# A change to a kernel

A Trainium2 kernel in Tile for eight cores. Each change is traced through the code before it is run; then its result is given, and at the end why.

## The inputs

From the reference program:

~~~python
kernel_name = 'mk_adj_resnorm_d2_adj_r2_54c998'
~~~

The reference program's inputs, by name, type and shape, before any split over the cores:

~~~text
x: bfloat16 [8, 2048, 128]
adj: bfloat16 [8, 2048, 2048]
L0_gnn_W: bfloat16 [128, 128]
L0_gnn_a: bfloat16 [128, 1]
L0_gnn_ln_g: bfloat16 [128]
L0_gnn_ln_b: bfloat16 [128]
L0_gnn_W1: bfloat16 [128, 128]
L0_gnn_b1: bfloat16 [128]
L0_gnn_W2: bfloat16 [128, 128]
L0_gnn_b2: bfloat16 [128]
L0_gnn_W3: bfloat16 [128, 128]
L0_gnn_b3: bfloat16 [128]
L1_gnn_W_proj: bfloat16 [128, 128]
L1_gnn_a_w: bfloat16 [1, 65]
L1_gnn_bias: bfloat16 [128]
~~~

## The kernel

This version passes the check below.

~~~python
import concourse.bass as bass
from concourse import mybir
from concourse.bass import MemoryType
from concourse.masks import make_identity
BF = mybir.dt.bfloat16
F32 = mybir.dt.float32
A = mybir.AluOpType
AF = mybir.ActivationFunctionType
AX = mybir.AxisListType
N = 2048
F = 128
NT = 16
H = 4
CT = 8
EPS = 1e-5
def input_shard_spec():
    b = ("core_a", "core_b", "hbm")
    return {"x": (b, None, None), "adj": (b, None, None)}
def kernel(tc, ins, outs):
    nc = tc.nc
    V, S, G, T = nc.vector, nc.scalar, nc.gpsimd, nc.tensor
    x = ins["x"][0]
    adj = ins["adj"][0]
    out = outs[0]
    nc.scalar.preload_act_table_set("natural_log_exp_and_others")
    import contextlib
    from collections import deque
    ET = mybir.EngineType
    with contextlib.ExitStack() as st:
        const = st.enter_context(tc.tile_pool(name="const", bufs=1))
        zp = st.enter_context(tc.tile_pool(name="zp", bufs=1, space=MemoryType.PSUM))
        ap_ = st.enter_context(tc.tile_pool(name="ap", bufs=1, space=MemoryType.PSUM))
        strm = st.enter_context(tc.tile_pool(name="strm", bufs=2))
        pc0 = st.enter_context(tc.tile_pool(name="pc0", bufs=1))
        wk = st.enter_context(tc.tile_pool(name="wk", bufs=1))
        dram = st.enter_context(tc.tile_pool(name="dram", bufs=1, space=MemoryType.DRAM))
        l0cm = tc.tile_pool(name="l0", bufs=1)
        l0 = l0cm.__enter__()
        def zt(k, shape, dt):
            return zp.tile(shape, dt, name=f"z{k}", tag=f"z{k}")
        def acct(shape, dt):
            return ap_.tile(shape, dt, name="acc", tag="acc")
        ms = tc.manual_schedule(engines={ET.PE, ET.Activation, ET.DVE, ET.Pool, ET.SP})
        st.enter_context(ms)
        def load(name, ap, shape, pool=const, eng=nc.scalar):
            t = pool.tile(shape, BF, name=name)
            eng.dma_start(out=t[:], in_=ap)
            return t
        aw = ins["L1_gnn_a_w"]
        xs = l0.tile([128, NT, F], BF, name="xs")
        blk = l0.tile([128, NT, 64], BF, name="blk")
        xsrc = x.rearrange("(t p) f -> p t f", p=128)
        nc.sync.dma_start(out=xs[:, 0:8], in_=xsrc[:, 0:8])
        W_ = load("W_", ins["L0_gnn_W"][:, :], [128, 128], l0)
        a_ = load("a_", ins["L0_gnn_a"][:, :], [128, 1], l0)
        weh = load("weh", aw[0, 64:65].partition_broadcast(128), [128, 1], l0)
        for hf in range(2):
            src = bass.AP(adj.tensor, adj.offset + hf * (64 * N + 64), [[N, 64], [128 * N + 128, NT], [1, 64]])
            nc.sync.dma_start(out=blk[64 * hf:64 * hf + 64], in_=src)
        nc.sync.dma_start(out=xs[:, 8:16], in_=xsrc[:, 8:16])
        ads = {}
        def adload(i):
            ads[i] = strm.tile([128, N], BF, name="ad", tag="ad", bufs=2)
            nc.sync.dma_start(out=ads[i][:], in_=adj[i * 128:(i + 1) * 128, :])
        adload(0)
        W1 = load("W1", ins["L0_gnn_W1"][:, :], [128, 128], l0)
        W2 = load("W2", ins["L0_gnn_W2"][:, :], [128, 128], l0)
        W3 = load("W3", ins["L0_gnn_W3"][:, :], [128, 128], l0)
        adload(1)
        idt = const.tile([128, 128], BF, name="idt")
        make_identity(nc, idt[:])
        Wp = load("Wp", ins["L1_gnn_W_proj"][:, :], [128, 128], l0, nc.gpsimd)
        wlr = l0.tile([128, 2], BF, name="wlr")
        for k in range(2):
            nc.gpsimd.dma_start(out=wlr[:, k:k + 1], in_=bass.AP(aw[0, 0:64].tensor, aw[0, 0:64].offset + 32 * k, [[0, 4], [1, 32], [1, 1]]))
        b1h = load("b1h", ins["L0_gnn_b1"][:].unsqueeze(1), [128, 1], l0, nc.gpsimd)
        b2h = load("b2h", ins["L0_gnn_b2"][:].unsqueeze(1), [128, 1], l0, nc.gpsimd)
        b3r = load("b3r", ins["L0_gnn_b3"][:].unsqueeze(0), [1, 128], l0, nc.gpsimd)
        lnb = load("lnb", ins["L0_gnn_ln_b"][:].partition_broadcast(128), [128, 128], l0, nc.gpsimd)
        lng = load("lng", ins["L0_gnn_ln_g"][:].partition_broadcast(128), [128, 128], l0, nc.gpsimd)
        bia = load("bia", ins["L1_gnn_bias"][:].partition_broadcast(128), [128, 128], const, nc.gpsimd)
        LR = l0.tile([128, 8], BF, name="LR")
        V.memset(LR[:], 0.0)
        ones1 = const.tile([1, 128], BF, name="ones1")
        V.memset(ones1[:], 1.0)
        zero = const.tile([128, 264], BF, name="zero")
        V.memset(zero[:], 0.0)
        epsc = const.tile([128, 1], F32, name="epsc")
        V.memset(epsc[:], EPS)
        w08 = const.tile([128, 1], F32, name="w08")
        w02 = const.tile([128, 1], F32, name="w02")
        wpen = const.tile([128, 1], F32, name="wpen")
        HT = 8
        Pbs = [l0.tile([128, HT, 128], BF, name=f"Pb{k}") for k in range(2)]
        V.memset(Pbs[0][:], 0.0)
        V.memset(Pbs[1][:], 0.0)
        warm = zt(0, [128, 1024], F32)
        for k in range(24):
            T.matmul(warm[:, (k % 2) * 512:(k % 2) * 512 + 264], zero[:, 0:128], zero[:], start=True, stop=True)
        x1 = const.tile([128, NT, F], BF, name="x1")
        g = const.tile([128, NT, H, 33], BF, name="g")
        g2 = const.tile([128, NT, H, 33], BF, name="g2")
        cc = const.tile([128, NT, H], F32, name="cc")
        ncc = const.tile([128, NT, H], F32, name="ncc")
        el = const.tile([128, NT, H], F32, name="el")
        U = [pc0.tile([128, N], BF, name=f"U{i}") for i in range(CT)]
        AT = [None, None]
        AT[0] = pc0.tile([128, NT, 1024], BF, name="AT0")
        def prep_u(i):
            S.activation(U[i][:], ads[i][:], AF.Exp, scale=w08[:, 0:1])
        adm = {}
        def prep_m(i, eng):
            pen = strm.tile([128, N], BF, name="pen", tag="pen", bufs=2)
            V.tensor_scalar(pen[:], ads[i][:], 1e-5, wpen[:, 0:1], A.is_le, A.mult)
            eng.tensor_tensor(pen[:], ads[i][:], pen[:], A.add)
            adm[i] = pen
        def prep_t(i, k):
            c, t = divmod(i, CT)
            pt = zt(k, [128, NT, 128], BF)
            for j in range(NT):
                T.transpose(pt[:, j, :], adm[i][:, j * 128:(j + 1) * 128], idt[:])
            S.activation(AT[c][:, :, t * 128:(t + 1) * 128], pt[:], AF.Exp, scale=w02[:, 0:1])
        def rstd_of(mv, nt, pool, nm):
            lnv = pool.tile([128, nt], F32, name=nm + "l", tag=nm + "l")
            S.activation(lnv[:], mv[:, :, 1], AF.Ln, bias=epsc[:, 0:1])
            r = pool.tile([128, nt], F32, name=nm + "r", tag=nm + "r")
            S.activation(r[:], lnv[:], AF.Exp, scale=-0.5)
            return r
        b1 = const.tile([128, 1], F32, name="b1")
        b2 = const.tile([128, 1], F32, name="b2")
        WT = l0.tile([128, 128], BF, name="WT")
        WpT = l0.tile([128, 128], BF, name="WpT")
        sm = l0.tile([128, 16], BF, name="sm")
        xb = l0.tile([128, NT, F], BF, name="xb")
        def setup_a():
            V.tensor_scalar(w08[:], weh[:], 0.8, None, A.mult)
            V.tensor_scalar(w02[:], weh[:], 0.2, None, A.mult)
            V.tensor_scalar(wpen[:], weh[:], -1e36, None, A.mult)
            wT_ps = zt(2, [128, 128], BF)
            T.transpose(wT_ps[:], W_[:], idt[:])
            V.tensor_copy(WT[:], wT_ps[:])
            sm_ps = zt(2, [128, 16], F32)
            T.matmul(sm_ps[:, 0:1], WT[:], a_[:], start=True, stop=True)
            V.tensor_copy(sm[:, 0:1], sm_ps[:, 0:1])
        def setup_b():
            V.tensor_copy(b1[:], b1h[:])
            V.tensor_copy(b2[:], b2h[:])
            for h in range(H):
                q = slice(32 * h, 32 * h + 32)
                V.tensor_copy(LR[q, h:h + 5:4], wlr[q, :])
            wpT_ps = zt(2, [128, 128], BF)
            T.transpose(wpT_ps[:], Wp[:], idt[:])
            V.tensor_copy(WpT[:], wpT_ps[:])
            sm_ps = zt(2, [128, 16], F32)
            T.matmul(sm_ps[:, 1:9], Wp[:], LR[:], start=True, stop=True)
            V.tensor_copy(sm[:, 1:9], sm_ps[:, 1:9])
        def l0_half(hv):
            t0 = hv * HT
            ts = slice(t0, t0 + HT)
            def lt(shape, dt, nm):
                return l0.tile(shape, dt, name=f"{nm}_{hv}")
            xT_ps = zt(hv, [128, HT, 128], BF)
            for t in range(HT):
                T.transpose(xT_ps[:, t, :], xs[:, t0 + t, :], idt[:])
            xT = lt([128, HT, 128], BF, "xT")
            V.tensor_copy(xT[:], xT_ps[:])
            yield
            e_ps = acct([128, 1024], F32)
            for t in range(HT):
                T.matmul(e_ps[:, t:t + 1], xT[:, t, :], sm[:, 0:1], start=True, stop=True)
            e = lt([128, HT], F32, "e")
            e0 = lt([128, HT], F32, "e0")
            V.tensor_copy(e0[:], e_ps[:, 0:HT])
            V.scalar_tensor_tensor(e[:], e0[:], 0.2, e0[:], A.mult, A.max)
            wh_ps = zt(hv, [128, HT, 128], F32)
            for t in range(HT):
                T.matmul(wh_ps[:, t, :], xT[:, t, :], W_[:], start=True, stop=True)
            Wh = lt([128, HT, 128], BF, "Wh")
            S.activation(Wh[:], wh_ps[:], AF.Copy)
            yield
            lg = lt([128, HT, 64], F32, "lg")
            V.tensor_tensor(lg[:], blk[:, ts, :], e[:].unsqueeze(2).to_broadcast([128, HT, 64]), A.mult)
            mx = lt([128, HT], F32, "mx")
            V.tensor_reduce(mx[:], lg[:], AX.X, A.max)
            V.tensor_tensor(lg[:], lg[:], mx[:].unsqueeze(2).to_broadcast([128, HT, 64]), A.subtract)
            pe = lt([128, HT, 64], BF, "pe")
            S.activation(pe[:], lg[:], AF.Exp)
            yield
            sme = lt([128, HT], F32, "sme")
            V.tensor_reduce(sme[:], pe[:], AX.X, A.add)
            rs = lt([128, HT], F32, "rs")
            V.reciprocal(rs[:], sme[:])
            Pb = Pbs[hv]
            for hf in range(2):
                q = slice(64 * hf, 64 * hf + 64)
                V.tensor_tensor(Pb[q, :, q], pe[q], rs[q].unsqueeze(2).to_broadcast([64, HT, 64]), A.mult)
            PT_ps = zt(hv, [128, HT, 128], BF)
            for t in range(HT):
                T.transpose(PT_ps[:, t, :], Pb[:, t, :], idt[:])
            yield
            PT = lt([128, HT, 128], BF, "PT")
            V.tensor_copy(PT[:], PT_ps[:])
            oT_ps = zt(hv, [128, HT, 128], F32)
            for t in range(HT):
                T.matmul(oT_ps[:, t, :], Wh[:, t, :], PT[:, t, :], start=True, stop=True)
            oT = lt([128, 1024], BF, "oT")
            S.activation(oT[:], oT_ps[:].rearrange("p a b -> p (a b)"), AF.Copy)
            yield
            prev = oT
            for nm, W, b in (("y1", W1, b1), ("y2", W2, b2)):
                yp = zt(hv, [128, 1024], F32)
                for k in range(2):
                    T.matmul(yp[:, k * 512:(k + 1) * 512], W[:], prev[:, k * 512:(k + 1) * 512], start=True, stop=True)
                y = lt([128, 1024], BF, nm)
                S.activation(y[:], yp[:], AF.Identity, bias=b[:, 0:1])
                yield
                y01 = l0.tile([128, 1024], BF, name="y01", tag="y01", bufs=2)
                V.tensor_scalar(y01[:], y[:], 0.01, None, A.mult)
                V.tensor_tensor(y[:], y[:], y01[:], A.max)
                prev = y
            zz = zt(hv, [128, HT, 128], F32)
            for t in range(HT):
                T.matmul(zz[:, t, :], PT[:, t, :], Wh[:, t, :], start=True, stop=False)
                T.matmul(zz[:, t, :], ones1[:], b3r[:], start=False, stop=False)
                T.matmul(zz[:, t, :], prev[:, t * 128:(t + 1) * 128], W3[:], start=False, stop=True)
            yield
            st6 = lt([128, HT, 6], F32, "st6")
            mv = lt([128, HT, 2], F32, "mv")
            for t in range(HT):
                V.bn_stats(st6[:, t, :], zz[:, t, :])
            for t in range(HT):
                V.bn_aggr(mv[:, t, :], st6[:, t, :])
            r = rstd_of(mv, HT, l0, f"ra{hv}")
            yield
            zn = lt([128, HT, 128], BF, "zn")
            for t in range(HT):
                V.tensor_scalar(zn[:, t, :], zz[:, t, :], mv[:, t, 0:1], r[:, t:t + 1], A.subtract, A.mult)
            V.tensor_tensor(zn[:], zn[:], lng[:].unsqueeze(1).to_broadcast([128, HT, 128]), A.mult)
            V.tensor_tensor(zn[:], zn[:], xb[:, ts, :], A.add)
            yield
            st6 = lt([128, HT, 6], F32, "st6b")
            mv = lt([128, HT, 2], F32, "mvb")
            for t in range(HT):
                V.bn_stats(st6[:, t, :], zn[:, t, :])
            for t in range(HT):
                V.bn_aggr(mv[:, t, :], st6[:, t, :])
            r = rstd_of(mv, HT, l0, f"rb{hv}")
            yield
            for t in range(HT):
                V.tensor_scalar(x1[:, t0 + t, :], zn[:, t, :], mv[:, t, 0:1], r[:, t:t + 1], A.subtract, A.mult)
            xT_ps = zt(hv, [128, HT, 128], BF)
            for t in range(HT):
                T.transpose(xT_ps[:, t, :], x1[:, t0 + t, :], idt[:])
            yield
            x1T = lt([128, HT, 128], BF, "x1T")
            V.tensor_copy(x1T[:], xT_ps[:])
            s_ps = acct([128, 1024], F32)
            for t in range(HT):
                T.matmul(s_ps[:, t * 8:t * 8 + 8], x1T[:, t, :], sm[:, 1:9], start=True, stop=True)
            sv = s_ps[:, 0:HT * 8].rearrange("p (t k) -> p t k", k=8)
            h_ps = zt(hv, [128, HT, H, 32], F32)
            for t in range(HT):
                T.matmul(h_ps[:, t].rearrange("p h d -> p (h d)"), x1T[:, t, :], WpT[:], start=True, stop=True)
            S.activation(el[:, ts, :], sv[:, :, 0:4], AF.Exp, scale=0.8)
            es = lt([128, HT, H], F32, "es")
            S.activation(es[:], sv[:, :, 4:8], AF.Exp)
            S.activation(cc[:, ts, :], sv[:, :, 4:8], AF.Exp, scale=-0.8)
            es2 = lt([128, HT, H], F32, "es2")
            S.activation(es2[:], sv[:, :, 4:8], AF.Exp, scale=0.2)
            yield
            if hv == 0:
                mkD(0, 0)
            V.tensor_scalar(ncc[:, ts, :], cc[:, ts, :], -1.0, None, A.mult)
            V.tensor_copy(g[:, ts, :, 32], es[:])
            V.tensor_copy(g2[:, ts, :, 32], es2[:])
            V.tensor_tensor(g[:, ts, :, 0:32], h_ps[:], es[:].unsqueeze(3).to_broadcast([128, HT, H, 32]), A.mult)
            V.tensor_tensor(g2[:, ts, :, 0:32], h_ps[:], es2[:].unsqueeze(3).to_broadcast([128, HT, H, 32]), A.mult)
        Ds = {}
        def mkD(c, pr, part=None):
            if part is None:
                part = range(CT)
            if (c, pr) not in Ds:
                Ds[c, pr] = wk.tile([128, CT, 2, 128], BF, name="D", tag="D", bufs=2)
            for t in part:
                for hh in range(2):
                    h = pr * 2 + hh
                    V.tensor_scalar(Ds[c, pr][:, t, hh, :], idt[:], el[:, c * CT + t, h:h + 1], None, A.mult)
        gens = [l0_half(0), l0_half(1)]
        def L(hv):
            return lambda: next(gens[hv], None)
        def M(i, eng):
            return lambda: prep_m(i, eng)
        def PU(i):
            return lambda: prep_u(i)
        def PT_(i):
            return lambda: prep_t(i, 2)
        def AL(i):
            return lambda: adload(i)
        def XB():
            G.tensor_tensor(xb[:], xs[:], lnb[:].unsqueeze(1).to_broadcast([128, NT, F]), A.add)
        a, b = L(0), L(1)
        for f in (setup_a, a, PU(0), M(0, G), a, b, setup_b, a, PU(1), M(1, G), b, PT_(0), AL(2), a, b,
                  a, PT_(1), AL(3), PU(2), M(2, G), b, XB, a, b, a, PU(3), PT_(2), AL(4), M(3, G), b, a,
                  b, PU(4), PT_(3), AL(5), M(4, V), a, b, a, PU(5), PT_(4), AL(6), M(5, G), b, a,
                  PU(6), PT_(5), AL(7), M(6, V), b, a, b, a, PU(7), PT_(6), M(7, V), b, a, PT_(7), a, b, b, b, b):
            f()
        for gn in gens:
            assert next(gn, "x") == "x"
        l0cm.__exit__(None, None, None)
        pc1 = st.enter_context(tc.tile_pool(name="pc1", bufs=1))
        U += [pc1.tile([128, N], BF, name=f"U{i}") for i in range(CT, NT)]
        AT[1] = pc1.tile([128, NT, 1024], BF, name="AT1")
        KJ = {0: "PA", 1: "DD"}
        PATJ = ["DD", "PA", "PP", "DD", "PA", "PA", "DD", "PA", "PP", "DD", "PA", "DD", "PA", "PA", "DD", "DD"]
        LAG = {"D": 2, "A": 3, "P": 5}
        rot = [0]
        side = deque()
        ags = {}
        def epi_steps(c):
            ag = ags[c]
            xc = x1[:, c * CT:(c + 1) * CT, :]
            y = wk.tile([128, CT, F], BF, name="y", tag="y", bufs=1)
            st6 = wk.tile([128, CT, 6], F32, name="fst", tag="fst")
            mv = wk.tile([128, CT, 2], F32, name="fmv", tag="fmv")
            V.tensor_tensor(y[:], ag[:], xc, A.add)
            yield
            V.tensor_tensor(y[:], y[:], bia[:].unsqueeze(1).to_broadcast([128, CT, F]), A.add)
            yield
            V.tensor_scalar(ag[:], y[:], 0.5, None, A.mult)
            V.tensor_tensor(y[:], y[:], ag[:], A.max)
            yield
            V.tensor_tensor(y[:], y[:], xc, A.add)
            yield
            for t in range(CT):
                V.bn_stats(st6[:, t, :], y[:, t, :])
                V.bn_aggr(mv[:, t, :], st6[:, t, :])
                if t % 2:
                    yield
            r = rstd_of(mv, CT, wk, "rf")
            yield
            o = wk.tile([128, CT, F], BF, name="o", tag="o", bufs=1)
            for t in range(CT):
                V.tensor_scalar(o[:, t, :], y[:, t, :], mv[:, t, 0:1], r[:, t:t + 1], A.subtract, A.mult)
                if t % 4 == 3:
                    yield
            sd = dram.tile([128, CT * F], BF, name=f"sd{c}")
            nc.sync.dma_start(out=sd[:], in_=o[:].rearrange("p t f -> p (t f)"))
            rv = dram.tile([8, 128, CT * F], BF, name=f"rv{c}")
            with tc.collective(replica_groups=[list(range(8))], shared_outs=[rv[:]], sems=1) as cl:
                (recv,) = cl.sems
                inc = cl.remote_dma_broadcast_einops(rv[:], sd[:], remote_sem=recv, repeat="R p f -> S R p f")
                cl.wait_inc(recv, inc, acquire=[rv[:]])
            for r8 in range(8):
                nc.sync.dma_start(
                    out=out[r8, c * 1024:(c + 1) * 1024, :].rearrange("(t p) f -> p t f", p=128),
                    in_=rv[r8].rearrange("p (t f) -> p t f", t=CT))
        def gen_side(gn):
            def f():
                if next(gn, "x") != "x":
                    side.appendleft(f)
            return f
        accs = {}
        def evac(stg):
            c, pr = stg
            acc = accs[stg]
            if pr == 0:
                ags[c] = wk.tile([128, CT, F], BF, name="ag", tag="ag", bufs=1)
            ag = ags[c]
            for b in range(2):
                av = acc[:, b, 0:264].rearrange("p (t h d) -> p t h d", t=4, h=2)
                rd = wk.tile([128, 4, 2], F32, name="rd", tag="rd", bufs=2)
                V.reciprocal(rd[:], av[:, :, :, 32])
                V.tensor_tensor(ag[:, b * 4:b * 4 + 4, pr * 64:pr * 64 + 64].rearrange("p t (h d) -> p t h d", h=2),
                                av[:, :, :, 0:32], rd[:].unsqueeze(3).to_broadcast([128, 4, 2, 32]), A.mult)
            if pr == 1:
                side.append(gen_side(epi_steps(c)))
        def agg(u):
            c, pr, j, hh, kd, E, kj = u
            stg = (c, pr)
            h = pr * 2 + hh
            if stg not in accs:
                accs[stg] = acct([128, 2, 512], F32)
                for b in range(2):
                    T.matmul(accs[stg][:, b, 0:264], zero[:, 0:128], zero[:], start=True, stop=False)
            acc = accs[stg]
            at = AT[c][:, j, :]
            if hh == 0 and kj != "DD":
                for t in range(CT):
                    o = (t % 4) * 66
                    T.matmul(acc[:, t // 4, o:o + 66], at[:, t * 128:(t + 1) * 128],
                             g2[:, j, pr * 2:pr * 2 + 2, :].rearrange("p h d -> p (h d)"),
                             start=False, stop=False, skip_group_check=True)
            for t in range(CT):
                o = (t % 4) * 66 + hh * 33
                T.matmul(acc[:, t // 4, o:o + 33], E[:, t * 128:(t + 1) * 128], g[:, j, h, :],
                         start=False, stop=False, skip_group_check=True)
        def closestage(stg):
            for b in range(2):
                T.matmul(accs[stg][:, b, 0:264], zero[:, 0:128], zero[:], start=False, stop=True)
            evac(stg)
        units = []
        for c in range(2):
            for pr in range(2):
                for j in range(NT):
                    for hh in range(2):
                        units.append((c, pr, j, hh, PATJ[j][hh], PATJ[j]))
        total = len(units)
        left = {}
        for u in units:
            left[u[0:2]] = left.get(u[0:2], 0) + 1
        pend = []
        order = [(c, pr) for c in range(2) for pr in range(2)]
        cur = 0
        hold = -1
        laterTT = []
        prepq = deque()
        for i in range(CT, NT):
            prepq.append(("m", i))
            prepq.append(("u", i))
            prepq.append(("t", i))
        n = 0
        adload(CT)
        adload(CT + 1)
        while n < total or pend or side or cur < 4:
            if n < total:
                c, pr, j, hh, kd, kj = units[n]
                h = pr * 2 + hh
                if (c, pr) not in Ds:
                    mkD(c, pr)
                z = zt(rot[0] % 3, [128, 1024], F32)
                rot[0] += 1
                for t in range(CT):
                    T.matmul(z[:, t * 128:(t + 1) * 128], U[c * CT + t][:, j * 128:(j + 1) * 128],
                             Ds[c, pr][:, t, hh, :], start=True, stop=True)
                E = wk.tile([128, 1024], BF, name="E", tag="E", bufs=7)
                at = AT[c][:, j, :]
                if kd == "D":
                    V.scalar_tensor_tensor(E[:], z[:], cc[:, j, h:h + 1], at, A.max, A.mult)
                else:
                    R = wk.tile([128, 1024], BF, name="R", tag="R", bufs=4)
                    S.activation(R[:], z[:], AF.Relu, bias=ncc[:, j, h:h + 1])
                    if kd == "P":
                        G.tensor_tensor(E[:], R[:], at, A.mult)
                    else:
                        laterTT.append((n + 1, E, R, at))
                pend.append((n + LAG[kd], (c, pr, j, hh, kd, E, kj)))
                if c == 0 and n >= 2 and (n % 5) in (2, 3, 4) and prepq:
                    while prepq:
                        k, i = prepq.popleft()
                        if k == "m":
                            prep_m(i, V)
                        elif k == "u":
                            prep_u(i)
                            if i + 2 < NT:
                                adload(i + 2)
                        else:
                            prep_t(i, rot[0] % 3)
                            rot[0] += 1
                        break
                if c == 0 and n == 30:
                    mkD(0, 1)
                if c == 0 and n == 60:
                    mkD(1, 0)
            for e in [e for e in laterTT if e[0] <= n]:
                V.tensor_tensor(e[1][:], e[2][:], e[3], A.mult)
                laterTT.remove(e)
            if side:
                side.popleft()()
            if n >= hold and cur < 4:
                due = [p for p in pend if p[0] <= n and p[1][0:2] == order[cur]]
                due.sort(key=lambda p: p[0])
                for p in due:
                    agg(p[1])
                    pend.remove(p)
                    left[order[cur]] -= 1
                if left[order[cur]] == 0:
                    closestage(order[cur])
                    cur += 1
                    hold = n + 2
            n += 1
~~~

## The check

Each version is built for the chip and then run in the instruction-level simulator with its race detector on. The run must end, and the outputs must be finite and agree with the reference within bounds. A version can fail by a data race, a semaphore race, a deadlock, NaN or inf, wrong values, a read of memory that it has not written, or a refusal by the build. The simulator fills memory that was never written with NaN and refuses most reads of bytes that still belong to an earlier tile. Tile gives a tile its slot at its first write; tiles of one tag take their slots in the order in which the code first writes them, while other ready work may be reordered; a deadlock over slots is found when the kernel is built. The race detector takes semaphore waits and drains, with what follows from them, as order. Queue order serves between TensorE's matmuls and transposes, except in the row-tile case below; on another engine it does not order a compute instruction's write after an earlier compute instruction's read, whatever the distance. It also counts as data races, when nothing orders them, two engines on one PSUM bank and 32-partition quadrant, reads included; two matmuls from different row tiles of one tiling mode into one bank and quadrant; and two Pool instructions in which different Q7 cores both read or both write the same 16 partitions, the cores being counted from each operand's start partition. A wait on an engine's compute instruction covers its earlier compute instructions. Most reads of SBUF or PSUM bytes last written under another tensor's name are refused, padding included.

## Change 1, to the kernel above

~~~diff
--- before.py
+++ after.py
@@ -102,24 +102,28 @@
         g2 = const.tile([128, NT, H, 33], BF, name="g2")
         cc = const.tile([128, NT, H], F32, name="cc")
         ncc = const.tile([128, NT, H], F32, name="ncc")
-        el = const.tile([128, NT, H], F32, name="el")
+        el = const.tile([128, NT, H], BF, name="el")
         U = [pc0.tile([128, N], BF, name=f"U{i}") for i in range(CT)]
         AT = [None, None]
         AT[0] = pc0.tile([128, NT, 1024], BF, name="AT0")
-        def prep_u(i):
-            S.activation(U[i][:], ads[i][:], AF.Exp, scale=w08[:, 0:1])
+        def prep_u(i, k):
+            q = slice(k * 1024, k * 1024 + 1024)
+            S.activation(U[i][:, q], ads[i][:, q], AF.Exp, scale=w08[:, 0:1])
         adm = {}
-        def prep_m(i, eng):
+        def prep_m(i):
             pen = strm.tile([128, N], BF, name="pen", tag="pen", bufs=2)
             V.tensor_scalar(pen[:], ads[i][:], 1e-5, wpen[:, 0:1], A.is_le, A.mult)
-            eng.tensor_tensor(pen[:], ads[i][:], pen[:], A.add)
+            nc.gpsimd.dma_start(out=pen[:], in_=adj[i * 128:(i + 1) * 128, :], accum_op=A.add)
             adm[i] = pen
+        pts = {}
         def prep_t(i, k):
+            pts[i] = zt(k, [128, NT, 128], BF)
+            for j in range(NT):
+                T.transpose(pts[i][:, j, :], adm[i][:, j * 128:(j + 1) * 128], idt[:])
+        def prep_x(i, k):
             c, t = divmod(i, CT)
-            pt = zt(k, [128, NT, 128], BF)
-            for j in range(NT):
-                T.transpose(pt[:, j, :], adm[i][:, j * 128:(j + 1) * 128], idt[:])
-            S.activation(AT[c][:, :, t * 128:(t + 1) * 128], pt[:], AF.Exp, scale=w02[:, 0:1])
+            q = slice(k * 8, k * 8 + 8)
+            S.activation(AT[c][:, q, t * 128:(t + 1) * 128], pts[i][:, q, :], AF.Exp, scale=w02[:, 0:1])
         def rstd_of(mv, nt, pool, nm):
             lnv = pool.tile([128, nt], F32, name=nm + "l", tag=nm + "l")
             S.activation(lnv[:], mv[:, :, 1], AF.Ln, bias=epsc[:, 0:1])
@@ -148,10 +152,10 @@
             for h in range(H):
                 q = slice(32 * h, 32 * h + 32)
                 V.tensor_copy(LR[q, h:h + 5:4], wlr[q, :])
-            wpT_ps = zt(2, [128, 128], BF)
+            wpT_ps = acct([128, 128], BF)
             T.transpose(wpT_ps[:], Wp[:], idt[:])
             V.tensor_copy(WpT[:], wpT_ps[:])
-            sm_ps = zt(2, [128, 16], F32)
+            sm_ps = acct([128, 16], F32)
             T.matmul(sm_ps[:, 1:9], Wp[:], LR[:], start=True, stop=True)
             V.tensor_copy(sm[:, 1:9], sm_ps[:, 1:9])
         def l0_half(hv):
@@ -233,8 +237,8 @@
             r = rstd_of(mv, HT, l0, f"ra{hv}")
             yield
             zn = lt([128, HT, 128], BF, "zn")
-            for t in range(HT):
-                V.tensor_scalar(zn[:, t, :], zz[:, t, :], mv[:, t, 0:1], r[:, t:t + 1], A.subtract, A.mult)
+            V.tensor_tensor(zn[:], zz[:], mv[:, :, 0].unsqueeze(2).to_broadcast([128, HT, 128]), A.subtract)
+            V.tensor_tensor(zn[:], zn[:], r[:].unsqueeze(2).to_broadcast([128, HT, 128]), A.mult)
             V.tensor_tensor(zn[:], zn[:], lng[:].unsqueeze(1).to_broadcast([128, HT, 128]), A.mult)
             V.tensor_tensor(zn[:], zn[:], xb[:, ts, :], A.add)
             yield
@@ -246,8 +250,8 @@
                 V.bn_aggr(mv[:, t, :], st6[:, t, :])
             r = rstd_of(mv, HT, l0, f"rb{hv}")
             yield
-            for t in range(HT):
-                V.tensor_scalar(x1[:, t0 + t, :], zn[:, t, :], mv[:, t, 0:1], r[:, t:t + 1], A.subtract, A.mult)
+            V.tensor_tensor(zn[:], zn[:], mv[:, :, 0].unsqueeze(2).to_broadcast([128, HT, 128]), A.subtract)
+            V.tensor_tensor(x1[:, ts, :], zn[:], r[:].unsqueeze(2).to_broadcast([128, HT, 128]), A.mult)
             xT_ps = zt(hv, [128, HT, 128], BF)
             for t in range(HT):
                 T.transpose(xT_ps[:, t, :], x1[:, t0 + t, :], idt[:])
@@ -282,27 +286,38 @@
             if (c, pr) not in Ds:
                 Ds[c, pr] = wk.tile([128, CT, 2, 128], BF, name="D", tag="D", bufs=2)
             for t in part:
-                for hh in range(2):
-                    h = pr * 2 + hh
-                    V.tensor_scalar(Ds[c, pr][:, t, hh, :], idt[:], el[:, c * CT + t, h:h + 1], None, A.mult)
+                pass
+            V.tensor_tensor(Ds[c, pr][:], idt[:].unsqueeze(1).unsqueeze(1).to_broadcast([128, CT, 2, 128]),
+                            el[:, c * CT:c * CT + CT, pr * 2:pr * 2 + 2].unsqueeze(3).to_broadcast([128, CT, 2, 128]), A.mult)
         gens = [l0_half(0), l0_half(1)]
         def L(hv):
             return lambda: next(gens[hv], None)
-        def M(i, eng):
-            return lambda: prep_m(i, eng)
-        def PU(i):
-            return lambda: prep_u(i)
-        def PT_(i):
-            return lambda: prep_t(i, 2)
-        def AL(i):
-            return lambda: adload(i)
         def XB():
             G.tensor_tensor(xb[:], xs[:], lnb[:].unsqueeze(1).to_broadcast([128, NT, F]), A.add)
+        pieces = deque()
+        for i in range(CT):
+            pieces.extend([("u", i, 0), ("u", i, 1), ("x", i, 0), ("x", i, 1)])
+        def pp(cnt):
+            def f():
+                for _ in range(cnt):
+                    if not pieces:
+                        return
+                    k, i, q = pieces.popleft()
+                    if k == "u":
+                        if q == 0:
+                            prep_m(i)
+                        else:
+                            prep_t(i, 2)
+                        prep_u(i, q)
+                        if q == 1 and i + 2 < CT:
+                            adload(i + 2)
+                    else:
+                        prep_x(i, q)
+            return f
         a, b = L(0), L(1)
-        for f in (setup_a, a, PU(0), M(0, G), a, b, setup_b, a, PU(1), M(1, G), b, PT_(0), AL(2), a, b,
-                  a, PT_(1), AL(3), PU(2), M(2, G), b, XB, a, b, a, PU(3), PT_(2), AL(4), M(3, G), b, a,
-                  b, PU(4), PT_(3), AL(5), M(4, V), a, b, a, PU(5), PT_(4), AL(6), M(5, G), b, a,
-                  PU(6), PT_(5), AL(7), M(6, V), b, a, b, a, PU(7), PT_(6), M(7, V), b, a, PT_(7), a, b, b, b, b):
+        P1, P2, P3 = pp(1), pp(2), pp(3)
+        for f in (setup_a, a, P1, a, b, P1, setup_b, a, b, P1, XB, a, b, P1, a, b, P1, a, b, P1, a, b, P2, a, b,
+                  P3, a, b, P3, a, b, P3, a, b, P3, a, b, P3, a, P3, b, a, P3, b, P3, a, b, b, b, b, pp(32)):
             f()
         for gn in gens:
             assert next(gn, "x") == "x"
@@ -310,8 +325,18 @@
         pc1 = st.enter_context(tc.tile_pool(name="pc1", bufs=1))
         U += [pc1.tile([128, N], BF, name=f"U{i}") for i in range(CT, NT)]
         AT[1] = pc1.tile([128, NT, 1024], BF, name="AT1")
-        KJ = {0: "PA", 1: "DD"}
-        PATJ = ["DD", "PA", "PP", "DD", "PA", "PA", "DD", "PA", "PP", "DD", "PA", "DD", "PA", "PA", "DD", "DD"]
+        SEQ = [list("DPDA" * 4 + "PADPDA" + "PADPDA" + "DPDA"), list("DPDAPA" * 4 + "DPDA" + "DPDA")]
+        def stage_units(c, pr):
+            us, js, open_ = [], iter(range(NT)), {}
+            for k in SEQ[c]:
+                cl = "D" if k == "D" else "R"
+                if cl in open_:
+                    us.append((c, pr, open_.pop(cl), 1, k, cl))
+                else:
+                    open_[cl] = next(js)
+                    us.append((c, pr, open_[cl], 0, k, cl))
+            assert not open_ and len(us) == 32
+            return us
         LAG = {"D": 2, "A": 3, "P": 5}
         rot = [0]
         side = deque()
@@ -384,7 +409,7 @@
                     T.matmul(accs[stg][:, b, 0:264], zero[:, 0:128], zero[:], start=True, stop=False)
             acc = accs[stg]
             at = AT[c][:, j, :]
-            if hh == 0 and kj != "DD":
+            if hh == 0 and kj != "D":
                 for t in range(CT):
                     o = (t % 4) * 66
                     T.matmul(acc[:, t // 4, o:o + 66], at[:, t * 128:(t + 1) * 128],
@@ -401,9 +426,7 @@
         units = []
         for c in range(2):
             for pr in range(2):
-                for j in range(NT):
-                    for hh in range(2):
-                        units.append((c, pr, j, hh, PATJ[j][hh], PATJ[j]))
+                units += stage_units(c, pr)
         total = len(units)
         left = {}
         for u in units:
@@ -415,9 +438,7 @@
         laterTT = []
         prepq = deque()
         for i in range(CT, NT):
-            prepq.append(("m", i))
-            prepq.append(("u", i))
-            prepq.append(("t", i))
+            prepq.extend([("u", i, 0), ("u", i, 1), ("x", i, 0)])
         n = 0
         adload(CT)
         adload(CT + 1)
@@ -444,19 +465,19 @@
                     else:
                         laterTT.append((n + 1, E, R, at))
                 pend.append((n + LAG[kd], (c, pr, j, hh, kd, E, kj)))
-                if c == 0 and n >= 2 and (n % 5) in (2, 3, 4) and prepq:
-                    while prepq:
-                        k, i = prepq.popleft()
-                        if k == "m":
-                            prep_m(i, V)
-                        elif k == "u":
-                            prep_u(i)
-                            if i + 2 < NT:
-                                adload(i + 2)
-                        else:
-                            prep_t(i, rot[0] % 3)
-                            rot[0] += 1
-                        break
+                while c == 0 and prepq and (25 - len(prepq)) * 5 <= (n - 2) * 2:
+                    k, i, q = prepq.popleft()
+                    if k == "u":
+                        if q == 0:
+                            prep_m(i)
+                        prep_u(i, q)
+                        if q == 1 and i + 2 < NT:
+                            adload(i + 2)
+                    else:
+                        prep_t(i, rot[0] % 3)
+                        rot[0] += 1
+                        prep_x(i, 0)
+                        prep_x(i, 1)
                 if c == 0 and n == 30:
                     mkD(0, 1)
                 if c == 0 and n == 60:
~~~

### Trace

1. Hunks in order.
- `el` becomes BF.
- `prep_u` writes half of `U[i]` per call.
- `prep_m` replaces the second add by a Pool-queue accumulating DMA into `pen`.
- `prep_t` is split: transposes into `pts[i]`, then `prep_x` per half.
- `setup_b` moves two PSUM tiles from tag z2 to tag acc.
- The two normalisations in `l0_half` become broadcast `tensor_tensor` ops.
- `mkD` becomes one broadcast `tensor_tensor`.
- The setup schedule becomes the `pieces` deque with P1/P2/P3.
- `PATJ` becomes `SEQ` and `stage_units`, and `agg` tests `kj != "D"`.
- The main-loop `prepq` pacing changes.

2. `el` in BF. The only reader is `mkD`. Its product `idt*el` was already stored in a BF tile `D`, and `idt` is 0 or 1. The old diagonal was an F32 value rounded to BF on output; the new one is rounded at the activation. The stored value is the same.

3. Is the new `mkD` operand legal? The output is [128,8,2,128]. `idt` has two step-0 dimensions, and `el[:, c*8:c*8+8, pr*2:pr*2+2]` has steps 4, 1, 0. That is three free dimensions, the same rank as the kept `g[:, ts, :, 0:32]` product. All operands are in SBUF from partition 0. With `for t in part: pass`, `part` is ignored, and no caller passes one. The call inside `l0_half(0)` for (0,0) reads `el[:, 0:8]`, written one step earlier. The call at n=30 also reads 0:8, and the one at n=60 reads 8:16, written in half 1. D has two slots: (1,0) at n=60 needs D(0,0), last read at n=31; (1,1) at n=96 needs D(0,1), last read at n=63.

4. Accumulating DMA: `nc.gpsimd.dma_start(out=pen[:], in_=adj[...], accum_op=A.add)`. The Trainium skill's DMA page ties per-element accumulate to SWDGE, and this is the Pool queue. Both sides are BF, so there is no cast. A row has 2048 elements, which equals the trn2 CCE maximum, not more. The page warns that another access of the same bytes beside an accumulate can lose data. Here V writes `pen` first, the DMA writes the same tile, and T reads it. These are write-after-write and read-after-write on a tracked tile, so waits are inserted. No second DMA targets that slot until pen(i+2), whose first write waits for the transposes of pen(i). The values are adj+0 or adj-1e36*w, as before. Whether the builder has some dtype check for BF accumulate is not shown.

5. `ads` slots (two). In (u,i,0) V and S read `ads[i]`; in (u,i,1) S reads the second half, and `adload(i+2)` follows. All readers are emitted before the slot is reused. In setup, i+2<8 stops at 7; 8 and 9 are loaded before the main loop, and (u,8,1) loads 10. The DMA source is DRAM `adj`, so it holds no `ads` slot.

6. z2 in setup. `setup_a` uses z2 twice, with each tile read by V. Pieces run u0,u1,x0,x1 for each i. `pts[0]` is allocated in (u,0,1), read in (x,0,0) and (x,0,1); `pts[1]` comes in (u,1,1), after both. Could `setup_b`, which runs between (u,0,1) and (x,0,0), deadlock on z2? It would if it still used z2, since `pts[0]` is then live; its tiles are now `acct(...)`, which closes this.

7. The acc tag. The order is e_ps(0) in a's second step, then wpT_ps and sm_ps in `setup_b`, then e_ps(1) in b's second step. Each is fully read in the step that writes it. b1 is needed in step 6 and b2 in step 7, after `setup_b`.

8. PSUM halves: `q = slice(k*8, k*8+8)` is 8*128*2 = 2048 bytes, exactly one bank. S reading the first half does not meet T in that bank, because the eight transposes precede it by dependency.

9. Generator counts. `l0_half` has 13 yields, so 14 calls finish it. The list gives a eight calls and b seven on its first line, and the second line with its trailing `b, b, b, b` carries both to 14 or more. Extra calls return None. XB is emitted after a's third step, while `xb` is read in step 10. The P1, P2 and P3 calls pop 6 + 2 + 24 = all 32 pieces before `l0cm.__exit__`, and `pp(32)` finds none left.

10. Normalisation. `zz` (PSUM F32) minus broadcast `mv[:, :, 0]` goes to BF `zn`, then is multiplied by `r`. Only one input is in PSUM. The zz tile stays live until its last read in step 10, and z{hv} is not reallocated between steps 8 and 10. The in-place patterns are identical, and one more BF rounding costs about 2^-9 relative. The second normalisation is alike, ending in x1[:, ts, :].

11. `stage_units`. SEQ[0] has 16+6+6+4 = 32 letters with D = 8+2+2+2 = 14 and R = 18, so 7+9 = 16 j values. SEQ[1] has 24+8 = 32 with D = 12 and R = 20, so 6+10 = 16. Both classes are even, so `open_` ends empty. Each R j has its hh=0 and hh=1 both in class R, so the g2 term added at hh==0 for both heads is due exactly once. D pairs skip it. The algebra max(z,c) = relu(z-c)+c with c*es = es2 still holds for P and A mixed in one pair.

12. E slots (7). The lags are D 2, A 3, P 5. In steady state, when unit n writes, at most n-5..n are live, which is six. Stage end: indices 28..31 are D,P,D,A; 29 is due at 34 and 31 at 34. Before aggregation at n=34 the live set is 29,31,32,33,34: five. It closes at 34 with hold 36, and at n=36 32..36 are live: five. Later stages behave alike at 98-100. An A tile is first written in iteration n+1 and aggregated at n+3. So the seven slots suffice. R (4) is freed by readers emitted by n+1.

13. Main-loop pacing. There are 24 items; the test is (25-len)*5 <= (n-2)*2. The first item gives 5 <= 6 at n=5. A middle one, the 12th, gives 60, so n=32. The last gives 120, so n=62. Units with c==0 end at n=63, so U[15] (n=57, 60) and AT[1]'s last part (n=62) precede the first c==1 read at n=64. `prep_t` takes `rot%3` and both `prep_x` calls follow at once, after the current unit's z readers, so no z slot is held open.

14. `ag`, one slot: chunk 0's stage closes near n=66 and its side steps take about a dozen iterations; the next `ag` is at n=98. All its readers are emitted by then.

15. Weighing: no definite fault was met. The riskiest new access is the accumulating DMA into `pen`, closed by `pen` being a tracked tile written by V before and read by `T.transpose` after, on the queue that permits accumulate. The residual doubts are an unseen builder check and the extra rounding. The forecast is that the version passes.

Verdict before the run: it passes the check (chance of passing: 84 in 100).

### Result

The version passed the check.

## Why change 1 passed

A near version deadlocked:

~~~text
concourse.bass_interp.DeadlockException: Deadlock detected!
Tile ad_440 (needed by I-441, InstDMACopy from kernel.py::64) is waiting for a slot of tag 'ad' (without tag= or offset=, a tile's tag is its name) of pool 'strm' (bufs=2); all of that tag's slots are held by ad_140, ad_302.
Tile z2_310 (needed by I-311, InstMatmult from kernel.py::156) is waiting for a slot of tag 'z2' (without tag= or offset=, a tile's tag is its name) of pool 'zp' (bufs=1); all of that tag's slots are held by z2_284.
If the tiles on a line above must be live at the same time, raise bufs= for their tag or give some of them another tag.
[cut]
~~~

From that version to this one:

~~~diff
--- before.py
+++ after.py
@@ -153,8 +153,8 @@
                 q = slice(32 * h, 32 * h + 32)
                 V.tensor_copy(LR[q, h:h + 5:4], wlr[q, :])
-            wpT_ps = zt(2, [128, 128], BF)
+            wpT_ps = acct([128, 128], BF)
             T.transpose(wpT_ps[:], Wp[:], idt[:])
             V.tensor_copy(WpT[:], wpT_ps[:])
-            sm_ps = zt(2, [128, 16], F32)
+            sm_ps = acct([128, 16], F32)
             T.matmul(sm_ps[:, 1:9], Wp[:], LR[:], start=True, stop=True)
             V.tensor_copy(sm[:, 1:9], sm_ps[:, 1:9])
@@ -439,5 +439,5 @@
         prepq = deque()
         for i in range(CT, NT):
-            prepq.extend([("u", i, 0), ("u", i, 1), ("x", i, 0), ("x", i, 1)])
+            prepq.extend([("u", i, 0), ("u", i, 1), ("x", i, 0)])
         n = 0
         adload(CT)
@@ -466,17 +466,17 @@
                         laterTT.append((n + 1, E, R, at))
                 pend.append((n + LAG[kd], (c, pr, j, hh, kd, E, kj)))
-                if c == 0 and n >= 2 and n % 2 == 0 and prepq:
+                while c == 0 and prepq and (25 - len(prepq)) * 5 <= (n - 2) * 2:
                     k, i, q = prepq.popleft()
                     if k == "u":
                         if q == 0:
                             prep_m(i)
-                        else:
-                            prep_t(i, rot[0] % 3)
-                            rot[0] += 1
                         prep_u(i, q)
                         if q == 1 and i + 2 < NT:
                             adload(i + 2)
                     else:
-                        prep_x(i, q)
+                        prep_t(i, rot[0] % 3)
+                        rot[0] += 1
+                        prep_x(i, 0)
+                        prep_x(i, 1)
                 if c == 0 and n == 30:
                     mkD(0, 1)
~~~

The weakest place is tag `z2` (one slot). The second `P1` runs `prep_t(0, 2)`, which fills `pts[0]`; its readers, the two `prep_x(0, ...)` calls, come only after `setup_b`. The passing lines `wpT_ps = acct([128, 128], BF)` and `sm_ps = acct([128, 16], F32)` keep `setup_b` off that slot.

The near version used `zt(2, ...)` there. Counting from its hunk header, kernel.py::156 is `T.transpose(wpT_ps[:], Wp[:], idt[:])`. It waits as z2_310 for z2_284, which is `pts[0]`: the slot is single, tiles of one tag are first written in code order, and `pts[0]` is the `z2` tile written just before. Under `manual_schedule` the releasing activations stand later on the Activation queue, behind ones that need TensorE work queued after this transpose. The `ad` line is likely a consequence: a later load waits for readers stuck in the same cycle.

The main loop also differed. With `n % 2 == 0`, `pts[8]` would be taken at n=4 on z2, unit 7 would want z2, and the last read would come at n=8: likely a second cycle, not run, since the printed message names only the first. Doing `prep_t` and both `prep_x` in one item closes it.

The rule, from the message: a tile waits while all of its tag's slots are held; here `z2` has one, and `pts[0]` holds it until its readers, the two `prep_x(0, ...)` calls, have run.

The trace in hindsight. The forecast was right. Step 6 decided it: it asked whether `setup_b` could deadlock on `z2` while `pts[0]` is live and closed that on the `acct(...)` lines, the very fault of the near run. Step 13 closed the main-loop counterpart with "both `prep_x` calls follow at once". Recounted: 14 D letters and 18 of class R (P or A) in SEQ[0], 12 and 20 in SEQ[1]; first, 12th and last prep items at n=5, 32 and 62; 13 yields.

Step 4 left the builder's view of a BF accumulating DMA open and step 15 the extra rounding; the pass settles both for this check, not for the chip.

To carry over. When a PSUM tile's fill and its reads are split into separately scheduled pieces under a manual schedule, list every tile of the same single-slot tag first written between them: where the reads stand queued behind work that waits for such a tile, it deadlocks, and moving that tile to another tag, raising `bufs=` or placing it after the last read is a cure.
